# A change to a kernel

A Trainium2 kernel in raw Bass. Each change is traced through the code before it is run; then its result is given, and at the end why.

## The inputs

From the reference program:

~~~python
kernel_name = 'mk_recurrent_d1_jaxref_r8_9c4b99'
~~~

The reference program's inputs, by name, type and shape:

~~~text
L0_attn_u: float32 [2, 1024, 512]
L0_attn_Lambda_ri: float32 [64, 2]
L0_attn_p_ri: float32 [64, 2]
L0_attn_q_ri: float32 [64, 2]
L0_attn_Vc_ri: float32 [64, 64, 2]
L0_attn_Ct_ri: float32 [1, 64, 2]
L0_attn_Bp: float32 [64, 1]
L0_attn_D: float32 [1]
L0_attn_log_step: float32 [1]
L0_ffn_w1: float32 [1376, 512]
L0_ffn_w3: float32 [1376, 512]
L0_ffn_w2: float32 [512, 1376]
L0_ffn_lora_A1: float32 [16, 512]
L0_ffn_lora_B1: float32 [1376, 16]
L0_ffn_lora_A3: float32 [16, 512]
L0_ffn_lora_B3: float32 [1376, 16]
L0_ffn_lora_A2: float32 [16, 1376]
L0_ffn_lora_B2: float32 [512, 16]
~~~

## The kernel

This version passes the check below. Parts that the changes do not touch are left out, as marked.

~~~python
from contextlib import ExitStack
import numpy as np
import concourse.bass as bass
from concourse import mybir
ALU = mybir.AluOpType
ACT = mybir.ActivationFunctionType
F32 = mybir.dt.float32
F32R = mybir.dt.float32r
P = 128
D = 512
HID = 1376
R = 16
LORA_SCALE = 2.0
ROWS = 2048
NS = 64
BLK = 512
NBLK = ROWS // BLK
RT = BLK // P
DC = D // P
HT = (HID + P - 1) // P
EPS = 1e-5
COS, MASK, SIGN, MINUS_HALF, EULER, MINUS_ONE, EPSILON, EYE = 0, 4, 6, 7, 9, 10, 14, 16
MINUS_LOG_STEP, TWO_OVER_STEP, MINUS_RE, MINUS_IM = 0, 1, 2, 3
def hs(j):
    return min(P, HID - j * P)
PAIRED_FROM = 3
def group(t):
    if t < PAIRED_FROM:
        return t, hs(t)
    t0 = t - (t - PAIRED_FROM) % 2
    return t0, hs(t0) + hs(t0 + 1)
def group_end(t):
    return t if t < PAIRED_FROM else group(t)[0] + 1
def part_chunks(t):
    if t < PAIRED_FROM:
        return range(DC)
    h = t - group(t)[0]
    return range(h * DC // 2, (h + 1) * DC // 2)
def part_cols(t):
    return len(part_chunks(t)) * group(t)[1]
LINE = 256
def tile_units(t0):
    return -(-group(t0)[1] * 4 // LINE) * LINE // 4
def w13_starts():
    at, top = {}, 0
    for t0 in sorted({group(t)[0] for t in range(HT)}):
        for kind in (1, 3):
            at[kind, t0] = top
            top += 2 * DC * tile_units(t0) * 4
    return at, top
W13_AT, W13_BYTES = w13_starts()
PART_AT = [sum(part_cols(u) for u in range(t)) for t in range(HT)]
ST_COLS = 2 * D + HID
MV_COLS = 2 * HID + D
LORA_COLS = ST_COLS + MV_COLS
A_COL = {1: 0, 3: D, 2: 2 * D}
B_COL = {1: ST_COLS, 3: ST_COLS + HID, 2: ST_COLS + 2 * HID}
FIRST_COLS = {1: 2 * D, 3: 2 * D + 2 * P, 2: 2 * D + 5 * P}
LORA_FIRST = 3 * D + 5 * P
LANES_ST, LANES_MV = ST_COLS * R // P, MV_COLS * R // P
STACK = ((1, 0), (0, 1), (0, 0))
STACK_STEP = P // R
PLAIN = {1: 1, 3: 1, 2: 0}
A_FIRST = {1: 0, 3: D, 2: 2 * D + 4 * P}
FOLD_FIRST = [(1, 0), (3, 0), (1, 1), (3, 1), (2, 0)]
def folds(place, j):
    if j == 0 or j == HT - 1:
        return []
    if j == 1:
        return {"gate": [(1, 2)], "up": [(3, 2), (1, 3)], "down": [(2, 1), (3, 3)]}[place]
    if place == "down":
        return [(2, j)] if j < HT - 2 else [(2, HT - 2), (2, HT - 1)]
    return [(1 if place == "gate" else 3, j + 2)] if j < HT - 2 else []
FOLDS = FOLD_FIRST + [f for j in range(HT) for p in ("gate", "up", "down") for f in folds(p, j)]
FOLD_NO = {f: n for n, f in enumerate(FOLDS)}
POOL_LO = [(3, 1), (1, 3), (3, 3), (3, 4)]
DVE_LO = [f for f in FOLDS if f not in POOL_LO]
NORM_AT_FIRST = {(HT - 1, "up"): (0,), (HT - 1, "down"): (1,), "out": (2, 3)}
SPLIT_AT_FIRST = {(HT - 1, "down"): (0,), "out": (1, 2, 3)}
NORM_AT = {(5, "down"): (0,), (6, "down"): (1,), (7, "down"): (2,), (8, "down"): (3,), "out": ()}
SPLIT_AT = {(6, "down"): (0,), (7, "down"): (1,), (8, "down"): (2,), (9, "down"): (3,), "out": ()}
MOMENTS_AT_FIRST = {(4, "down"): (0,), (5, "down"): (1,), (6, "down"): (2, 3)}
MOMENTS_AT = {(r, "down"): (r,) for r in range(RT)}
RECIPROCAL_AT = [(2, "down"), (3, "down")]
KAPPA_AT, KROW_AT = (5, "gate"), (6, "down")
TOEPLITZ_AT = (8, "up")
# ... lines 87 to 96 left out
def spare_table():
    table, count = {}, [0, 0]
    for n, use in enumerate(spare_uses()):
        table[use] = (n % 2, count[n % 2])
        count[n % 2] += 1
    for c in (0, 1):
        table["conv", 0, c] = (c, count[c])
    return table
SPARE = spare_table()
def spare(b, use, first):
    if first:
        return SPARE[use]
    bank, n = SPARE["conv", 0, use[2]]
    return bank, n + b
def s4_constants():
    L = D
# ... lines 113 to 115 left out
    half = np.pi * l / L
# ... lines 117 to 121 left out
    powers = np.tile([-0.5, -0.5, np.e, -1.0, -1.0, -1.0, -1.0, EPS, EPS], (P, 1))
# ... lines 123 to 129 left out
def build(nc, x, xT, w1, w3, w2, lora, lora_st, lora_mv, s4_lanes, s4_vc, s4_bp, s4_scalars, trig, lanes, dft, outT):
    ctx = ExitStack()
    with ctx:
        base = (nc.sbuf_base + 63) // 64 * 64
        def at(name, shape, off, dt=F32):
            return nc.alloc_sbuf_tensor_at(name, shape, dt, offset=base + off)
        top = [0]
        def put(name, shape, dt=F32, line=32):
            off = (top[0] + line - 1) // line * line
            top[0] = off + int(np.prod(shape[1:])) * 4
            return at(name, shape, off, dt)
# ... lines 141 to 149 left out
        xn_off = top[0]
        xn = put("xn", [P, RT, D])
        g = put("g", [P, BLK])
        tz = put("tz", [P, D])
        lane_c = put("lane_c", [P, EYE + P])
        lane_d = put("lane_d", [P, 8])
        stats = put("stats", [P, 2, 6])
        moments = put("moments", [P, 4, 2])
        scales = put("scales", [P, 2, RT])
        bp_sb = put("bp_sb", [NS, 1])
        scal = put("scal", [P, 2])
        small = put("small", [P, 4])
        bvec = put("bvec", [P, 2])
        vmat = put("vmat", [P, 8])
        vtmp = put("vtmp", [P, 16])
        kap = put("kap", [P, 4, 8])
        cplx = put("cplx", [P, 12, 4])
        coef = put("coef", [P, 4])
        assert base + top[0] <= nc.sbuf_usable_end
        xnt = at("normal_rows", [P, 2, 2, DC, BLK], xt_off)
        raw = at("raw", [P, 6, BLK], xt_off + 2 * DC * BLK * 4)
        lr = at("lora_first", [R, LORA_FIRST], W13_AT[1, 7])
        spread = at("lora_spread", [P, LANES_ST + LANES_MV], W13_AT[3, 3])
        spread_hl = at("lora_spread_split", [P, 2, LANES_ST + LANES_MV], W13_AT[1, 5], F32R)
        s4_tile = 5
        top[0] = w2f_off + s4_tile * 2 * D * 4
        trig_sb = put("trig_sb", [P, 2, D])
        den_re = put("den_re", [P, D])
# ... lines 178 to 193 left out
        k_dram = nc.dram_tensor("k_scratch", [P, P + D], F32, kind="Internal")
        scales_dram = nc.dram_tensor("scales_scratch", [2, BLK], F32, kind="Internal")
        def bank(name):
            return ctx.enter_context(nc.psum_tensor(name, [P, BLK], F32))
        h1, h3 = bank("h1"), bank("h3")
# ... lines 199 to 201 left out
        OUT_ORDER = (3, 2, 1, 0)
        def sem(name):
            return ctx.enter_context(nc.semaphore(name))
        x_in = [sem(f"x_in{i}") for i in range(RT)]
        rows_in = [sem(f"rows_in{i}") for i in range(2)]
        raw_in = [sem(f"raw_in{i}") for i in range(6)]
        lora_in, const_in = sem("lora_in"), sem("const_in")
        spread_in, stack_in, stack_cleared = sem("spread_in"), sem("stack_in"), sem("stack_cleared")
        s4_in, bvec_in, dft_in = sem("s4_in"), sem("bvec_in"), sem("dft_in")
        res0_in, res_in = sem("res0_in"), sem("res_in")
        scale_rows_in, tz_in = sem("scale_rows_in"), sem("tz_in")
        out_done, scales_stored, k_stored = sem("out_done"), sem("scales_stored"), sem("k_stored")
        stats_done, stats_seen, moments_ready = sem("stats_done"), sem("stats_seen"), sem("moments_ready")
        eps_added, rstd_ready, shift_step, shift_ready = map(sem, ("eps_added", "rstd_ready", "shift_step", "shift_ready"))
        xn_ready, xt_turned = sem("xn_ready"), sem("xt_turned")
        scaled, normed = sem("scaled"), sem("normed")
        xhi_done, xlo_done = sem("xhi_done"), sem("xlo_done")
        fold_ready, fold_added, whi_done = sem("fold_ready"), sem("fold_added"), sem("whi_done")
        wlo_done, wlo_pool = sem("wlo_done"), sem("wlo_pool")
        spread_hi, spread_lo = sem("spread_hi"), sem("spread_lo")
        spare_free = [sem("spare_free0"), sem("spare_free1")]
        h1_ready, h3_ready, silu_done, g_done = map(sem, ("h1_ready", "h3_ready", "silu_done", "g_done"))
        ghi_done, glo_done, g_used = map(sem, ("ghi_done", "glo_done", "g_used"))
        g_cleared, table_loaded = sem("g_cleared"), sem("table_loaded")
        conv_ready, f_ready, gate_done, conv_used, res_done = map(
            sem, ("conv_ready", "f_ready", "gate_done", "conv_used", "res_done"))
        small_ready, den_ready, mag_ready, inv_ready, res_ready = map(
            sem, ("small_ready", "den_ready", "mag_ready", "inv_ready", "res_ready"))
# ... lines 230 to 235 left out
        def w13_tile(kind, j, hl):
            t0 = group(j)[0]
            n = DC * tile_units(t0)
            s = W13_AT[kind, t0] // 4 + hl * n
            u = (j - t0) * P
            return w13[:, s:s + n].rearrange("p (c u) -> p c u", c=DC)[:, :, u:u + P]
        def folded(kind, j, hl):
            if kind == 2:
                return w2f[0:hs(j), j, hl, :]
            t0, units = group(j)
            n = DC * tile_units(t0)
            s = W13_AT[kind, t0] // 4 + hl * n
            chunks = part_chunks(j)
            return w13[:, s:s + n].rearrange("p (c u) -> p c u", c=DC)[:, chunks[0]:chunks[-1] + 1, 0:units]
        def raw_slot(kind, j):
            return (kind - 1) * 2 + j % 2
        def raw_tile(kind, j):
            s = raw_slot(kind, j)
            if kind == 2:
                return raw[0:hs(j), s, :]
            return raw[:, s, 0:part_cols(j)].rearrange("p (c u) -> p c u", u=group(j)[1])
        def fold_cols(kind, j):
            return D if kind == 2 else part_cols(j)
        def wait_split(eng, kind, j):
            if (kind, j) in POOL_LO:
                eng.wait_ge(wlo_pool, POOL_LO.index((kind, j)) + 1)
            else:
                eng.wait_ge(wlo_done, DVE_LO.index((kind, j)) + 1)
        def resid(par, c):
            return xres[:, bass.ds(par * half_res + c * BLK, BLK)]
        def row_tile(b, r):
            if isinstance(b, int) and b < 2:
                return (xn, rows_1)[b][:, r, :]
            return rows_next[:, r % 2, :]
        def wait_residual(eng, b):
            if isinstance(b, int) and b == 0:
                eng.wait_ge(res0_in, 16)
            else:
                eng.wait_ge(res_in, 16 * b)
        def wait_group(eng, kind, j):
            for t in range(group(j)[0], group_end(j) + 1):
                wait_split(eng, kind, t)
        block = ctx.enter_context(nc.Block())
        @block.sync
        def _(sync):
            def load_rows(b, pair):
                src = x[bass.ds(b * BLK, BLK), :].rearrange("(p r) d -> p r d", r=RT)[:, 2 * pair:2 * pair + 2, :]
                if isinstance(b, int) and b < 2:
                    dst = rows_1[:, 2 * pair:2 * pair + 2, :]
                else:
                    sync.wait_ge(stats_done, b * RT + 2 * pair)
                    dst = rows_next[:, :, :]
                sync.dma_start(dst, src).then_inc(rows_in[pair], 16)
            def spread_scales(b):
                sync.wait_ge(shift_ready, (b + 1) * (RT // 2))
                sync.dma_start(scales_dram[:, :].rearrange("k (p r) -> p k r", r=RT), scales[:, :, :]) \
                    .then_inc(scales_stored, 16)
                sync.wait_ge(scales_stored, 16 * b)
                row = bass.AP(tensor=scales_dram, offset=0, ap=[[0, P], [BLK, 2], [1, BLK]])
                sync.dma_start(scale_rows[:, :, :], row).then_inc(scale_rows_in, 16)
            def load_raw(kind, j):
                if j >= 2:
                    wait_split(sync, kind, j - 2)
                if kind == 2:
                    src = w2[j * P:j * P + hs(j), :]
                else:
                    src = (w1 if kind == 1 else w3)[:, PART_AT[j]:PART_AT[j] + part_cols(j)]
                s = raw_slot(kind, j)
                dst = raw[0:hs(j), s, :] if kind == 2 else raw[:, s, 0:part_cols(j)]
                sync.dma_start(dst, src).then_inc(raw_in[s], 16)
            def load_residual(b, par):
                dst = xres[:, bass.ds(par * half_res, DC * BLK)].rearrange("p (c r) -> p c r", c=DC)
                src = xT[:, :, bass.ds(b * BLK, BLK)]
                sync.dma_start(dst, src).then_inc(res0_in if isinstance(b, int) and b == 0 else res_in, 16)
            def store(b, par):
                for n, c in enumerate(OUT_ORDER):
                    sync.wait_ge(res_done, b * DC + n + 1)
                    sync.dma_start(outT[c * P:(c + 1) * P, bass.ds(b * BLK, BLK)], resid(par, c)).then_inc(out_done, 16)
            def load_tile(r):
                sync.dma_start(xn[:, r, :], x[r * P:(r + 1) * P, :]).then_inc(x_in[r], 16)
            load_tile(0)
            sync.dma_start(lr[:, :], lora).then_inc(lora_in, 16)
            load_tile(1)
            sync.dma_start(lane_c[:, :], lanes).then_inc(const_in, 16)
            load_raw(1, 0)
            load_tile(2)
            load_tile(3)
            load_raw(3, 0)
            sync.dma_start(spread[:, 0:LANES_ST], lora_st).then_inc(spread_in, 16)
            sync.dma_start(spread[:, LANES_ST:LANES_ST + LANES_MV], lora_mv).then_inc(spread_in, 16)
            for kind, j in FOLD_FIRST[2:]:
                load_raw(kind, j)
            sync.dma_start(lane_d[:, :], s4_lanes).then_inc(s4_in, 16)
            sync.dma_start(scal[:, :], s4_scalars.to_broadcast([P, 2])).then_inc(s4_in, 16)
# ... lines 330 to 334 left out
            sync.wait_ge(spread_lo, 1)
            sync.wait_ge(stack_cleared, 2)
            for n, (st, mv) in enumerate(STACK):
                for hl, cols, lane_cols in ((st, slice(0, ST_COLS), slice(0, LANES_ST)),
                                            (mv, slice(ST_COLS, LORA_COLS), slice(LANES_ST, LANES_ST + LANES_MV))):
                    sync.dma_start(lst[n:P:STACK_STEP, cols].bitcast(F32).rearrange("r (k c) -> r k c", k=P // R),
                                   spread_hl[:, hl, lane_cols].bitcast(F32)).then_inc(stack_in, 16)
            early = [(1, 2), (3, 2), (1, 3), (3, 3)]
            for kind, j in early:
# ... lines 344 to 349 left out
            load_rows(1, 1)
            sync.wait_ge(xt_turned, RT)
            load_residual(1, 1)
            for kind, j in later[6:]:
# ... lines 354 to 368 left out
        def _(act):
            def fold_hi(kind, j):
                act.wait_ge(fold_added, FOLD_NO[kind, j] + 1)
                if (kind, j) == (1, rows_tile):
                    act.wait_ge(stats_done, 2 * RT)
                nc.scalar.copy(folded(kind, j, 0), raw_tile(kind, j)).then_inc(whi_done, 1)
            def rows_hi(r):
                act.wait_ge(xt_turned, r + 1)
                nc.scalar.copy(xt[:, 0, 0, :, r * P:(r + 1) * P],
                               f[r][:, :].rearrange("p (c u) -> p c u", c=DC)).then_inc(xhi_done, 1)
            def next_hi(b, c, par):
                act.wait_ge(normed, (b - 1) * DC + c + 1)
                nc.scalar.copy(xt[:, par, 0, c, :], xnt[:, par, 1, c, :]).then_inc(xhi_done, 1)
            def hidden(b, j):
                t = b * HT + j
                act.wait_ge(h1_ready, t + 1)
                if not (isinstance(b, int) and t == 0):
                    act.wait_ge(glo_done, t)
                nc.scalar.activation(g[:, :], h1[:, :], ACT.Silu).then_inc(silu_done, 1)
            def hidden_hi(b, j):
                t = b * HT + j
                act.wait_ge(g_done, t + 1)
                if j > 0:
                    act.wait_ge(g_used, b * (HT - 1) + j)
                elif not isinstance(b, int) or b > 0:
                    act.wait_ge(f_ready, b * DC)
                nc.scalar.copy(ghl[:, 0, :], g[:, :]).then_inc(ghi_done, 1)
            def rows_norm(r):
                act.wait_ge(shift_ready, r // 2 + 1)
                nc.scalar.activation(xn[:, r, :], xn[:, r, :], ACT.Identity, bias=scales[:, 1, r:r + 1],
                                     scale=scales[:, 0, r:r + 1]).then_inc(xn_ready, 1)
            def out_gate(b):
                for n, c in enumerate(OUT_ORDER):
                    e = b * DC + n
                    act.wait_ge(f_ready, e + 1)
                    if n >= 2 or not isinstance(b, int) or b > 0:
                        act.wait_ge(res_done, e - 1)
                    nc.scalar.activation(gate[:, n % 2, :], f[c][:, :], ACT.Silu).then_inc(gate_done, 1)
            def body(b, par_next, first, last):
                norm_at = NORM_AT_FIRST if first else NORM_AT
                for j in range(HT):
                    for place in ("gate", "up", "down"):
                        if place == "gate" and not (first and j == 0):
                            hidden(b, j)
                        if first:
                            for kind, t in folds(place, j):
                                fold_hi(kind, t)
                        if place == "up":
                            hidden_hi(b, j)
                        for c in () if last else norm_at.get((j, place), ()):
                            next_hi(b + 1, c, par_next)
                        if first and (j, place) == (1, "gate"):
                            act.wait_ge(s4_in, 16 * 3)
                            act.wait_ge(small_ready, 1)
                            for out, trig_row, n in ((den_re, 1, MINUS_RE), (den_im, 1, MINUS_IM), (res, 0, TWO_OVER_STEP)):
                                nc.scalar.activation(out[:, :], trig_sb[:, trig_row, :], ACT.Identity,
                                                     scale=small[:, n:n + 1]).then_inc(den_ready, 1)
                        if first and (j, place) == KAPPA_AT:
                            act.wait_ge(kappa_ready, 1)
                            nc.scalar.copy(kap[:, :, :], sp[SPARE[("kappa",)][0]][:, 0:32].rearrange("p (c k) -> p c k", c=4)) \
                                .then_inc(kappa_copied, 1)
                            act.wait_ge(kappa_copied, 1)
                            act.sem_inc(spare_free[SPARE[("kappa",)][0]], 1)
                        if first and (j, place) == KROW_AT:
                            act.wait_ge(krow_ready, 1)
                            nc.scalar.copy(even_odd[:, :, :],
                                           sp[SPARE[("krow",)][0]][:, :].rearrange("p (a t) -> p a t", a=2)) \
                                .then_inc(krow_copied, 1)
                            act.wait_ge(krow_copied, 1)
                            act.sem_inc(spare_free[SPARE[("krow",)][0]], 1)
                        if first and (j, place) == TOEPLITZ_AT:
                            act.wait_ge(tz_in, 16)
                            nc.scalar.copy(tzs[:, 0, :], tz[:, :]).then_inc(tz_hi, 1)
                for c in () if last else norm_at["out"]:
                    next_hi(b + 1, c, par_next)
                out_gate(b)
            act.wait_ge(g_cleared, 1)
            nc.scalar.activation(g[:, P:P + 1], g[:, 0:1], ACT.Silu).then_inc(table_loaded, 1)
            nc.scalar.copy(lst[:, ST_COLS:LORA_COLS], g[:, 0:1].to_broadcast([P, MV_COLS])).then_inc(stack_cleared, 1)
            rows_norm(0)
            rows_norm(1)
            fold_hi(1, 0)
            rows_hi(0)
            rows_hi(1)
            rows_norm(2)
            rows_norm(3)
            fold_hi(3, 0)
            rows_hi(2)
            rows_hi(3)
            act.wait_ge(spread_in, 32)
            nc.scalar.copy(spread_hl[:, 0, :], spread[:, :]).then_inc(spread_hi, 1)
            fold_hi(1, 1)
            hidden(0, 0)
            fold_hi(3, 1)
            fold_hi(2, 0)
            act.wait_ge(b_ready, 1)
            nc.scalar.copy(bvec[:, :], sp[SPARE[("B",)][0]][:, 0:2]).then_inc(b_copied, 1)
            act.wait_ge(b_copied, 1)
            act.sem_inc(spare_free[SPARE[("B",)][0]], 1)
            body(0, 1, True, False)
            with act.Fori(1, NBLK - 1) as b:
                body(b, (b + 1) % 2, False, False)
            body(NBLK - 1, None, False, True)
        @block.vector
        def _(dve):
            def fold_add(kind, j):
                n = FOLD_NO[kind, j]
                bk = SPARE["fold", (kind, j)][0]
                dve.wait_ge(raw_in[raw_slot(kind, j)], 16 * (j // 2 + 1))
                dve.wait_ge(fold_ready, n + 1)
                rt = raw_tile(kind, j)
                low = sp[bk][0:rt.shape[0], 0:fold_cols(kind, j)]
                if kind != 2:
                    low = low.rearrange("p (c u) -> p c u", u=group(j)[1])
                nc.vector.scalar_tensor_tensor(out=rt, in0=low,
                                               scalar=LORA_SCALE, in1=rt, op0=ALU.mult, op1=ALU.add) \
                    .then_inc(fold_added, 1)
                dve.wait_ge(fold_added, n + 1)
                dve.sem_inc(spare_free[bk], 1)
            def fold_lo(kind, j):
                if (kind, j) in POOL_LO:
                    return
                dve.wait_ge(whi_done, FOLD_NO[kind, j] + 1)
                nc.vector.tensor_tensor(folded(kind, j, 1), raw_tile(kind, j), folded(kind, j, 0).bitcast(F32),
                                        ALU.subtract).then_inc(wlo_done, 1)
            def rows_moments(b, r):
                i = b * RT + r
                if isinstance(b, int) and b == 0:
                    dve.wait_ge(x_in[r], 16)
                else:
                    dve.wait_ge(rows_in[r // 2], 16 * b)
                nc.vector.bn_stats(stats[:, r % 2, :], row_tile(b, r)).then_inc(stats_done, 1)
                dve.wait_ge(stats_done, i + 1)
                dve.sem_inc(stats_seen, 1)
                nc.vector.bn_aggr(moments[:, r, :], stats[:, r % 2, :]).then_inc(moments_ready, 1)
            def rows_lo(r):
                dve.wait_ge(xhi_done, r + 1)
                nc.vector.tensor_tensor(xt[:, 0, 1, :, r * P:(r + 1) * P],
                                        f[r][:, :].rearrange("p (c u) -> p c u", c=DC),
                                        xt[:, 0, 0, :, r * P:(r + 1) * P].bitcast(F32),
                                        ALU.subtract).then_inc(xlo_done, 1)
            def next_shift(b, c, par):
                dve.wait_ge(scaled, (b - 1) * DC + c + 1)
                part = xnt[:, par, 1, c, :]
                nc.vector.tensor_tensor(part, part, scale_rows[:, 1, :], ALU.add).then_inc(normed, 1)
            def next_lo(b, c, par):
                dve.wait_ge(xhi_done, b * DC + c + 1)
                nc.vector.tensor_tensor(xt[:, par, 1, c, :], xnt[:, par, 1, c, :],
                                        xt[:, par, 0, c, :].bitcast(F32), ALU.subtract).then_inc(xlo_done, 1)
            def hidden_mul(b, j):
                t = b * HT + j
                dve.wait_ge(silu_done, t + 1)
                dve.wait_ge(h3_ready, t + 1)
                nc.vector.tensor_tensor(g[:, :], g[:, :], h3[:, :], ALU.mult).then_inc(g_done, 1)
            def hidden_lo(b, j):
                t = b * HT + j
                dve.wait_ge(ghi_done, t + 1)
                nc.vector.tensor_tensor(ghl[:, 1, :], g[:, :], ghl[:, 0, :].bitcast(F32),
                                        ALU.subtract).then_inc(glo_done, 1)
            def out_sum(b, par):
                for n, c in enumerate(OUT_ORDER):
                    e = b * DC + n
                    dve.wait_ge(gate_done, e + 1)
                    dve.wait_ge(conv_ready, e + 1)
                    nc.vector.tensor_tensor(gate[:, n % 2, :], gate[:, n % 2, :], conv[c][:, :], ALU.mult) \
                        .then_inc(conv_used, 1)
                    dve.wait_ge(conv_used, e + 1)
                    if c < 2:
                        dve.sem_inc(spare_free[c], 1)
                    wait_residual(dve, b)
                    nc.vector.tensor_tensor(resid(par, c), resid(par, c), gate[:, n % 2, :], ALU.add) \
                        .then_inc(res_done, 1)
            def body(b, par, par_next, first, last):
                norm_at = NORM_AT_FIRST if first else NORM_AT
                split_at = SPLIT_AT_FIRST if first else SPLIT_AT
                moments_at = MOMENTS_AT_FIRST if first else MOMENTS_AT
                late = []
                for j in range(HT):
                    for place in ("gate", "up", "down"):
                        if place == "up" and not (first and j == 0):
                            hidden_mul(b, j)
                        if first:
                            now = folds(place, j)
                            for f_ in late:
                                fold_lo(*f_)
                            for f_ in now:
                                fold_add(*f_)
                            for f_ in now[:-1]:
                                fold_lo(*f_)
                            late = now[-1:]
                        if place == "up":
                            hidden_lo(b, j)
                        if first and (j, place) in RECIPROCAL_AT:
                            n = RECIPROCAL_AT.index((j, place))
                            dve.wait_ge(mag_ready, 1)
                            part = mag[:, n * D // len(RECIPROCAL_AT):(n + 1) * D // len(RECIPROCAL_AT)]
                            nc.vector.reciprocal(part, part).then_inc(inv_ready, 1)
                        for c in () if last else norm_at.get((j, place), ()):
                            next_shift(b + 1, c, par_next)
                        for c in () if last else split_at.get((j, place), ()):
                            next_lo(b + 1, c, par_next)
                        for r in () if last else moments_at.get((j, place), ()):
                            rows_moments(b + 1, r)
                if not last:
                    for c in norm_at["out"]:
                        next_shift(b + 1, c, par_next)
                    for c in split_at["out"]:
                        next_lo(b + 1, c, par_next)
                out_sum(b, par)
            nc.vector.memset(g[:, 0:P], 0.0).then_inc(g_cleared, 1)
            rows_moments(0, 0)
            rows_moments(0, 1)
            rows_moments(0, 2)
            fold_add(1, 0)
            rows_moments(0, 3)
            fold_lo(1, 0)
            rows_lo(0)
            rows_lo(1)
            fold_add(3, 0)
            fold_lo(3, 0)
            rows_lo(2)
            rows_lo(3)
            fold_add(1, 1)
            fold_lo(1, 1)
            fold_add(3, 1)
            fold_lo(3, 1)
            hidden_mul(0, 0)
            fold_add(2, 0)
            fold_lo(2, 0)
            body(0, 0, 1, True, False)
            with dve.Fori(1, NBLK - 1) as b:
                body(b, b % 2, (b + 1) % 2, False, False)
            body(NBLK - 1, (NBLK - 1) % 2, None, False, True)
        @block.tensor
        def _(pe):
            def take(b, use, first):
                bk, n = spare(b, use, first)
                if not isinstance(n, int) or n > 0:
                    pe.wait_ge(spare_free[bk], n)
                return sp[bk]
            def fold(kind, j):
                bankt = take(0, ("fold", (kind, j)), True)
                plain = j <= PLAIN[kind]
                a, bc = (A_FIRST[kind], FIRST_COLS[kind]) if plain else (A_COL[kind], B_COL[kind])
                fac = lr if plain else lst
                if (kind, j) == (1, PLAIN[1] + 1):
                    pe.wait_ge(stack_in, 2 * len(STACK) * 16)
                if kind == 2:
                    mm = pe.matmul(bankt[0:hs(j), :], fac[:, a + j * P:a + j * P + hs(j)], fac[:, bc:bc + D],
                                   start=True, stop=True)
                else:
                    t0, units = group(j)
                    for n, c in enumerate(part_chunks(j)):
                        mm = pe.matmul(bankt[:, n * units:(n + 1) * units], fac[:, a + c * P:a + (c + 1) * P],
                                       fac[:, bc + t0 * P:bc + t0 * P + units], start=True, stop=True)
                mm.then_inc(fold_ready, 1)
            def turn_rows(r):
                pe.wait_ge(xn_ready, r + 1)
                for c in range(DC):
                    mm = pe.transpose(f[r][:, c * P:(c + 1) * P], xn[:, r, c * P:(c + 1) * P], lane_c[:, EYE:EYE + P])
                mm.then_inc(xt_turned, 1)
            def three(out, w, m, start, stop):
                pe.matmul(out, w[1], m[0], start=start, stop=False)
                pe.matmul(out, w[0], m[1], start=False, stop=False)
                return pe.matmul(out, w[0], m[0], start=False, stop=stop)
            def hidden(b, par, j, kind, out, rows=slice(0, BLK)):
                for c in range(DC):
                    if j == 0 and kind == 1 and not (isinstance(b, int) and b == 0):
                        pe.wait_ge(xlo_done, b * DC + c + 1)
                    mm = three(out[:, rows], [w13_tile(kind, j, hl)[:, c, :] for hl in (0, 1)],
                               [xt[:, par, hl, c, rows] for hl in (0, 1)], c == 0, c == DC - 1)
                return mm
            def keep_busy(n):
                for _ in range(n):
                    pe.matmul(h1[:, 0:P], g[:, 0:P], g[:, 0:P], start=True, stop=True)
            def start():
                lo, hi = slice(0, BLK // 2), slice(BLK // 2, BLK)
                pe.wait_ge(g_cleared, 1)
                keep_busy(7)
                pe.wait_ge(lora_in, 16)
                fold(1, 0)
                fold(3, 0)
                keep_busy(1)
                pe.wait_ge(const_in, 16)
                turn_rows(0)
                turn_rows(1)
                keep_busy(2)
                pe.wait_ge(whi_done, 1)
                pe.wait_ge(xhi_done, RT // 2)
                for c in range(DC):
                    pe.matmul(h1[:, lo], w13_tile(1, 0, 0)[:, c, :], xt[:, 0, 0, c, lo], start=(c == 0), stop=False)
                wait_split(pe, 1, 0)
                pe.wait_ge(xlo_done, RT // 2)
                for c in range(DC):
                    pe.matmul(h1[:, lo], w13_tile(1, 0, 1)[:, c, :], xt[:, 0, 0, c, lo], start=False, stop=False)
                    pe.matmul(h1[:, lo], w13_tile(1, 0, 0)[:, c, :], xt[:, 0, 1, c, lo], start=False, stop=(c == DC - 1))
                turn_rows(2)
                turn_rows(3)
                wait_split(pe, 3, 0)
                hidden(0, 0, 0, 3, h3, lo)
                fold(1, 1)
                pe.wait_ge(xlo_done, RT)
                hidden(0, 0, 0, 1, h1, hi).then_inc(h1_ready, 1)
                fold(3, 1)
                hidden(0, 0, 0, 3, h3, hi).then_inc(h3_ready, 1)
                fold(2, 0)
                bankt = take(0, ("B",), True)
                pe.wait_ge(bvec_in, 32)
                for ri in range(2):
                    mm = pe.matmul(bankt[:, ri:ri + 1], vc_sb[:, ri * P:(ri + 1) * P], bp_sb[:, :], start=True, stop=True)
                mm.then_inc(b_ready, 1)
            def down_wait(b, j):
                t = b * HT + j
                pe.wait_ge(ghi_done, t + 1)
                pe.wait_ge(glo_done, t + 1)
                if j == 0 and (not isinstance(b, int) or b > 0):
                    pe.wait_ge(gate_done, b * DC)
            def down_chunk(j, c):
                return three(f[c][:, :], [w2f[:, j, hl, c * P:(c + 1) * P] for hl in (0, 1)],
                             [ghl[:, hl, :] for hl in (0, 1)], j == 0, j == HT - 1)
            def down(b, j):
                down_wait(b, j)
                for c in range(DC):
                    mm = down_chunk(j, c)
                mm.then_inc(g_used, 1)
# ... lines 694 to 725 left out
            def body(b, par, first):
                if first:
                    start()
                for j in range(1 if first else 0, HT):
                    t = b * HT + j
                    if first:
                        wait_group(pe, 1, j)
                    if j > 0:
                        pe.wait_ge(silu_done, t)
                    else:
                        pe.wait_ge(conv_used, (b - 1) * DC + 1)
                    if first and j == HT - 1:
                        pe.wait_ge(pads_cleared, 3)
                    hidden(b, par, j, 1, h1).then_inc(h1_ready, 1)
                    if first:
                        extras(j, "gate")
                    if first:
                        wait_group(pe, 3, j)
                    if j > 0:
                        pe.wait_ge(g_done, t)
                    else:
                        pe.wait_ge(conv_used, (b - 1) * DC + 2)
                    hidden(b, par, j, 3, h3).then_inc(h3_ready, 1)
                    if first:
                        extras(j, "up")
                    if j > 0:
                        if first:
                            wait_split(pe, 2, j - 1)
                        down(b, j - 1)
                    if first:
                        extras(j, "down")
                if first:
                    pe.wait_ge(tz_lo, 1)
                    wait_split(pe, 2, HT - 1)
                for n, c in enumerate(OUT_ORDER):
                    if n < DC - 1:
                        convolve(b, par, c, first)
                    if n == 0:
                        down_wait(b, HT - 1)
                    down_chunk(HT - 1, c).then_inc(f_ready, 1)
                    if n == DC - 1:
                        convolve(b, par, c, first)
# ... lines 768 to 771 left out
        def _(pool):
            steps = [0]
            def then(ins):
                steps[0] += 1
                ins.then_inc(s4_step, 1)
                pool.wait_ge(s4_step, steps[0])
            def ts(out, a, scalar, op):
                return nc.gpsimd.tensor_scalar(out, a, scalar, None, op)
            def tt(out, a, c, op):
                return nc.gpsimd.tensor_tensor(out, a, c, op)
            def rows_rstd(b, r):
                two, n = slice(r, r + 2), b * (RT // 2) + r // 2 + 1
                pool.wait_ge(moments_ready, b * RT + r + 2)
                tt(scales[:, 0, two], moments[:, two, 1], lane_c[:, EPSILON:EPSILON + 2], ALU.add).then_inc(eps_added, 1)
                pool.wait_ge(eps_added, n)
                tt(scales[:, 0, two], scales[:, 0, two], lane_c[:, MINUS_HALF:MINUS_HALF + 2], ALU.pow) \
                    .then_inc(rstd_ready, 1)
                pool.wait_ge(rstd_ready, n)
                tt(scales[:, 1, two], moments[:, two, 0], scales[:, 0, two], ALU.mult).then_inc(shift_step, 1)
                pool.wait_ge(shift_step, n)
                tt(scales[:, 1, two], scales[:, 1, two], lane_c[:, MINUS_ONE:MINUS_ONE + 2], ALU.mult) \
                    .then_inc(shift_ready, 1)
            def next_scale(b, par):
                pool.wait_ge(scale_rows_in, 16 * b)
                pool.wait_ge(res_in, 16 * b)
                for c in range(DC):
                    tt(xnt[:, par, 1, c, :], resid(par, c), scale_rows[:, 0, :], ALU.mult).then_inc(scaled, 1)
            nc.gpsimd.memset(lst[:, 0:ST_COLS].bitcast(F32), 0.0).then_inc(stack_cleared, 1)
            pool.wait_ge(const_in, 16)
            for r in range(0, RT, 2):
                rows_rstd(0, r)
            def fold_lo(kind, j):
                pool.wait_ge(whi_done, FOLD_NO[kind, j] + 1)
                tt(folded(kind, j, 1), raw_tile(kind, j), folded(kind, j, 0).bitcast(F32), ALU.subtract) \
                    .then_inc(wlo_pool, 1)
                pool.wait_ge(wlo_pool, POOL_LO.index((kind, j)) + 1)
            pool.wait_ge(spread_hi, 1)
            tt(spread_hl[:, 1, :], spread[:, :], spread_hl[:, 0, :].bitcast(F32), ALU.subtract).then_inc(spread_lo, 1)
            pool.wait_ge(spread_lo, 1)
            fold_lo(3, 1)
            pool.wait_ge(s4_in, 16 * 3)
            then(ts(small[:, MINUS_LOG_STEP:MINUS_LOG_STEP + 1], scal[:, 1:2], -1.0, ALU.mult))
            then(tt(small[:, TWO_OVER_STEP:TWO_OVER_STEP + 1], lane_c[:, EULER:EULER + 1],
                    small[:, MINUS_LOG_STEP:MINUS_LOG_STEP + 1], ALU.pow))
            then(ts(small[:, TWO_OVER_STEP:TWO_OVER_STEP + 1], small[:, TWO_OVER_STEP:TWO_OVER_STEP + 1], 2.0, ALU.mult))
            then(ts(small[:, MINUS_RE:MINUS_IM + 1], lane_d[:, 0:2], -1.0, ALU.mult))
            pool.sem_inc(small_ready, 1)
            pool.wait_ge(den_ready, 3)
            then(tt(den_im[:, :], den_im[:, :], res[:, :], ALU.add))
            then(tt(mag[:, :], den_re[:, :], den_re[:, :], ALU.mult))
            then(tt(res[:, :], den_im[:, :], den_im[:, :], ALU.mult))
            tt(mag[:, :], mag[:, :], res[:, :], ALU.add).then_inc(mag_ready, 1)
            for kind, j in POOL_LO[1:]:
                fold_lo(kind, j)
            then(ts(vtmp[:, 0:1], lane_d[:, 3:4], lane_c[:, SIGN:SIGN + 1], ALU.mult))
            then(ts(vtmp[:, 1:2], lane_d[:, 5:6], lane_c[:, SIGN:SIGN + 1], ALU.mult))
            pool.wait_ge(b_copied, 1)
            v = vmat[:, :].rearrange("p (k r) -> p k r", r=2)
            for ui, (ua, ub) in enumerate([(lane_d[:, 4:5], vtmp[:, 1:2]), (lane_d[:, 2:3], vtmp[:, 0:1])]):
# ... lines 831 to 849 left out
            def cmul(re, im, a, c, t0, t1):
                then(tt(t0, a[0], c[0], ALU.mult))
                then(tt(t1, a[1], c[1], ALU.mult))
                then(tt(re, t0, t1, ALU.subtract))
                then(tt(t0, a[0], c[1], ALU.mult))
                then(tt(t1, a[1], c[0], ALU.mult))
                then(tt(im, t0, t1, ALU.add))
# ... lines 857 to 875 left out
            tt(coef[:, 0:2], q[8][:, 0:2], q[0][:, 0:2], ALU.subtract).then_inc(coef_ready, 1)
            tt(coef[:, 2:4], q[1][:, 0:2], q[9][:, 2:4], ALU.add).then_inc(coef_ready, 1)
            then(nc.gpsimd.memset(krow[:, 0:P], 0.0))
            pool.wait_ge(krow_copied, 1)
            then(tt(krow[:, P:P + D // 2], even_odd[:, 0, :], even_odd[:, 1, :], ALU.add))
            then(tt(krow[:, P + D - 1:P + D // 2 - 1:-1], even_odd[:, 0, :], even_odd[:, 1, :], ALU.subtract))
            tt(krow[:, P:P + 1], krow[:, P:P + 1], scal[:, 0:1], ALU.add).then_inc(krow_done, 1)
            pool.wait_ge(krow_done, 1)
            pool.dma_start(k_dram[:, :], krow[:, :]).then_inc(k_stored, 16)
            pool.wait_ge(k_stored, 16)
            shifted = bass.AP(tensor=k_dram, offset=P, ap=[[P + D - 1, P], [1, D]])
            pool.dma_start(tz[:, :], shifted).then_inc(tz_in, 16)
            pool.wait_ge(xn_ready, RT)
            rows_rstd(1, 0)
            pool.wait_ge(tz_hi, 1)
# ... lines 891 to 893 left out
            for kind in (1, 3):
                s, n = W13_AT[kind, t0] // 4, 2 * DC * tile_units(t0)
                pad = w13[:, s:s + n].rearrange("p (q u) -> p q u", q=2 * DC)[:, :, units:2 * P]
                nc.gpsimd.memset(pad.bitcast(F32), 0.0).then_inc(pads_cleared, 1)
                pool.wait_ge(pads_cleared, kind // 2 + 1)
            nc.gpsimd.memset(w2f[hs(HT - 1):P, HT - 1, :, :].bitcast(F32), 0.0).then_inc(pads_cleared, 1)
            pool.wait_ge(pads_cleared, 3)
            pool.wait_ge(wlo_done, len(DVE_LO))
# ... lines 902 to 907 left out
def kernel(L0_attn_u, L0_attn_Lambda_ri, L0_attn_p_ri, L0_attn_q_ri, L0_attn_Vc_ri, L0_attn_Ct_ri, L0_attn_Bp,
# ... lines 909 to 915 left out
    def turned_tiles(w):
        wt = _np.asarray(w).T.reshape(DC, P, HID)
        parts = [wt[part_chunks(t)[0]:part_chunks(t)[-1] + 1, :, group(t)[0] * P:group(t)[0] * P + group(t)[1]]
                 for t in range(HT)]
        return _np.concatenate([p_.transpose(1, 0, 2).reshape(P, -1) for p_ in parts], axis=1)
# ... lines 921 to 946 left out
    args = [nc.dram_tensor(f"{k}_dram", a.shape, _mybir.dt.from_np(a.dtype), kind="ExternalInput").ap()
            for k, a in arrays.items()]
    args.append(nc.dram_tensor("outT_dram", (D, ROWS), F32, kind="ExternalOutput").ap())
# ... lines 950 to 953 left out
~~~

## The check

Each version is built for the chip and then run in the instruction-level simulator with its race detector on. The run must end, and the outputs must be finite and agree with the reference within bounds. A version can fail by a data race, a semaphore race, a deadlock, NaN or inf, wrong values, a read of memory that it has not written, or a refusal by the build. The simulator fills memory that was never written with NaN and refuses most reads of bytes that still belong to an earlier tile.

## Change 1, to the kernel above

~~~diff
--- before.py
+++ after.py
@@ -73,7 +73,7 @@
     return [(1 if place == "gate" else 3, j + 2)] if j < HT - 2 else []
 FOLDS = FOLD_FIRST + [f for j in range(HT) for p in ("gate", "up", "down") for f in folds(p, j)]
 FOLD_NO = {f: n for n, f in enumerate(FOLDS)}
-POOL_LO = [(3, 1), (1, 3), (3, 3), (3, 4)]
+POOL_LO = [(3, 0), (3, 1), (1, 3), (3, 3), (3, 4)]
 DVE_LO = [f for f in FOLDS if f not in POOL_LO]
 NORM_AT_FIRST = {(HT - 1, "up"): (0,), (HT - 1, "down"): (1,), "out": (2, 3)}
 SPLIT_AT_FIRST = {(HT - 1, "down"): (0,), "out": (1, 2, 3)}
@@ -159,6 +159,7 @@
         bp_sb = put("bp_sb", [NS, 1])
         scal = put("scal", [P, 2])
         small = put("small", [P, 4])
+        half = put("half", [P, 1])
         bvec = put("bvec", [P, 2])
         vmat = put("vmat", [P, 8])
         vtmp = put("vtmp", [P, 16])
@@ -168,7 +169,7 @@
         assert base + top[0] <= nc.sbuf_usable_end
         xnt = at("normal_rows", [P, 2, 2, DC, BLK], xt_off)
         raw = at("raw", [P, 6, BLK], xt_off + 2 * DC * BLK * 4)
-        lr = at("lora_first", [R, LORA_FIRST], W13_AT[1, 7])
+        lr = at("lora_first", [P, LORA_FIRST], W13_AT[1, 7])
         spread = at("lora_spread", [P, LANES_ST + LANES_MV], W13_AT[3, 3])
         spread_hl = at("lora_spread_split", [P, 2, LANES_ST + LANES_MV], W13_AT[1, 5], F32R)
         s4_tile = 5
@@ -213,6 +214,8 @@
         out_done, scales_stored, k_stored = sem("out_done"), sem("scales_stored"), sem("k_stored")
         stats_done, stats_seen, moments_ready = sem("stats_done"), sem("stats_seen"), sem("moments_ready")
         eps_added, rstd_ready, shift_step, shift_ready = map(sem, ("eps_added", "rstd_ready", "shift_step", "shift_ready"))
+        first_eps, first_rstd, first_shift = sem("first_eps"), sem("first_rstd"), sem("first_shift")
+        half_set, factors_cleared = sem("half_set"), sem("factors_cleared")
         xn_ready, xt_turned = sem("xn_ready"), sem("xt_turned")
         scaled, normed = sem("scaled"), sem("normed")
         xhi_done, xlo_done = sem("xhi_done"), sem("xlo_done")
@@ -287,7 +290,7 @@
                     dst = rows_next[:, :, :]
                 sync.dma_start(dst, src).then_inc(rows_in[pair], 16)
             def spread_scales(b):
-                sync.wait_ge(shift_ready, (b + 1) * (RT // 2))
+                sync.wait_ge(shift_ready, b * (RT // 2))
                 sync.dma_start(scales_dram[:, :].rearrange("k (p r) -> p k r", r=RT), scales[:, :, :]) \
                     .then_inc(scales_stored, 16)
                 sync.wait_ge(scales_stored, 16 * b)
@@ -314,11 +317,10 @@
             def load_tile(r):
                 sync.dma_start(xn[:, r, :], x[r * P:(r + 1) * P, :]).then_inc(x_in[r], 16)
             load_tile(0)
-            sync.dma_start(lr[:, :], lora).then_inc(lora_in, 16)
-            load_tile(1)
+            load_raw(1, 0)
             sync.dma_start(lane_c[:, :], lanes).then_inc(const_in, 16)
-            load_raw(1, 0)
-            load_tile(2)
+            sync.wait_ge(factors_cleared, 2)
+            sync.dma_start(lr[0:R, :], lora).then_inc(lora_in, 16)
             load_tile(3)
             load_raw(3, 0)
             sync.dma_start(spread[:, 0:LANES_ST], lora_st).then_inc(spread_in, 16)
@@ -394,7 +396,7 @@
                     act.wait_ge(f_ready, b * DC)
                 nc.scalar.copy(ghl[:, 0, :], g[:, :]).then_inc(ghi_done, 1)
             def rows_norm(r):
-                act.wait_ge(shift_ready, r // 2 + 1)
+                act.wait_ge(first_shift, r + 1)
                 nc.scalar.activation(xn[:, r, :], xn[:, r, :], ACT.Identity, bias=scales[:, 1, r:r + 1],
                                      scale=scales[:, 0, r:r + 1]).then_inc(xn_ready, 1)
             def out_gate(b):
@@ -442,29 +444,31 @@
                 for c in () if last else norm_at["out"]:
                     next_hi(b + 1, c, par_next)
                 out_gate(b)
+            for r in (1, 2):
+                act.dma_start(xn[:, r, :], x[r * P:(r + 1) * P, :]).then_inc(x_in[r], 16)
             act.wait_ge(g_cleared, 1)
             nc.scalar.activation(g[:, P:P + 1], g[:, 0:1], ACT.Silu).then_inc(table_loaded, 1)
             nc.scalar.copy(lst[:, ST_COLS:LORA_COLS], g[:, 0:1].to_broadcast([P, MV_COLS])).then_inc(stack_cleared, 1)
             rows_norm(0)
             rows_norm(1)
+            rows_hi(0)
             fold_hi(1, 0)
-            rows_hi(0)
             rows_hi(1)
+            act.wait_ge(spread_in, 32)
+            nc.scalar.copy(spread_hl[:, 0, :], spread[:, :]).then_inc(spread_hi, 1)
+            fold_hi(3, 0)
             rows_norm(2)
+            fold_hi(1, 1)
             rows_norm(3)
-            fold_hi(3, 0)
+            fold_hi(3, 1)
             rows_hi(2)
             rows_hi(3)
-            act.wait_ge(spread_in, 32)
-            nc.scalar.copy(spread_hl[:, 0, :], spread[:, :]).then_inc(spread_hi, 1)
-            fold_hi(1, 1)
-            hidden(0, 0)
-            fold_hi(3, 1)
             fold_hi(2, 0)
             act.wait_ge(b_ready, 1)
             nc.scalar.copy(bvec[:, :], sp[SPARE[("B",)][0]][:, 0:2]).then_inc(b_copied, 1)
             act.wait_ge(b_copied, 1)
             act.sem_inc(spare_free[SPARE[("B",)][0]], 1)
+            hidden(0, 0)
             body(0, 1, True, False)
             with act.Fori(1, NBLK - 1) as b:
                 body(b, (b + 1) % 2, False, False)
@@ -501,6 +505,10 @@
                 dve.wait_ge(stats_done, i + 1)
                 dve.sem_inc(stats_seen, 1)
                 nc.vector.bn_aggr(moments[:, r, :], stats[:, r % 2, :]).then_inc(moments_ready, 1)
+            def rows_first(r):
+                rows_moments(0, r)
+                dve.wait_ge(moments_ready, r + 1)
+                nc.vector.tensor_scalar(scales[:, 0, r:r + 1], moments[:, r, 1:2], EPS, None, ALU.add).then_inc(first_eps, 1)
             def rows_lo(r):
                 dve.wait_ge(xhi_done, r + 1)
                 nc.vector.tensor_tensor(xt[:, 0, 1, :, r * P:(r + 1) * P],
@@ -576,25 +584,24 @@
                         next_lo(b + 1, c, par_next)
                 out_sum(b, par)
             nc.vector.memset(g[:, 0:P], 0.0).then_inc(g_cleared, 1)
-            rows_moments(0, 0)
-            rows_moments(0, 1)
-            rows_moments(0, 2)
+            nc.vector.memset(lr[:, 0:LORA_FIRST // 2], 0.0).then_inc(factors_cleared, 1)
+            rows_first(0)
+            rows_first(1)
+            rows_first(2)
             fold_add(1, 0)
-            rows_moments(0, 3)
+            rows_first(3)
+            fold_add(3, 0)
+            rows_lo(0)
             fold_lo(1, 0)
-            rows_lo(0)
             rows_lo(1)
-            fold_add(3, 0)
-            fold_lo(3, 0)
+            fold_add(1, 1)
+            fold_add(3, 1)
+            fold_lo(1, 1)
+            fold_add(2, 0)
             rows_lo(2)
             rows_lo(3)
-            fold_add(1, 1)
-            fold_lo(1, 1)
-            fold_add(3, 1)
-            fold_lo(3, 1)
+            fold_lo(2, 0)
             hidden_mul(0, 0)
-            fold_add(2, 0)
-            fold_lo(2, 0)
             body(0, 0, 1, True, False)
             with dve.Fori(1, NBLK - 1) as b:
                 body(b, b % 2, (b + 1) % 2, False, False)
@@ -644,39 +651,37 @@
             def start():
                 lo, hi = slice(0, BLK // 2), slice(BLK // 2, BLK)
                 pe.wait_ge(g_cleared, 1)
-                keep_busy(7)
+                keep_busy(11)
                 pe.wait_ge(lora_in, 16)
                 fold(1, 0)
-                fold(3, 0)
-                keep_busy(1)
                 pe.wait_ge(const_in, 16)
                 turn_rows(0)
+                fold(3, 0)
                 turn_rows(1)
-                keep_busy(2)
+                fold(1, 1)
+                fold(3, 1)
                 pe.wait_ge(whi_done, 1)
                 pe.wait_ge(xhi_done, RT // 2)
                 for c in range(DC):
                     pe.matmul(h1[:, lo], w13_tile(1, 0, 0)[:, c, :], xt[:, 0, 0, c, lo], start=(c == 0), stop=False)
+                fold(2, 0)
+                turn_rows(2)
                 wait_split(pe, 1, 0)
                 pe.wait_ge(xlo_done, RT // 2)
                 for c in range(DC):
                     pe.matmul(h1[:, lo], w13_tile(1, 0, 1)[:, c, :], xt[:, 0, 0, c, lo], start=False, stop=False)
                     pe.matmul(h1[:, lo], w13_tile(1, 0, 0)[:, c, :], xt[:, 0, 1, c, lo], start=False, stop=(c == DC - 1))
-                turn_rows(2)
                 turn_rows(3)
-                wait_split(pe, 3, 0)
-                hidden(0, 0, 0, 3, h3, lo)
-                fold(1, 1)
-                pe.wait_ge(xlo_done, RT)
-                hidden(0, 0, 0, 1, h1, hi).then_inc(h1_ready, 1)
-                fold(3, 1)
-                hidden(0, 0, 0, 3, h3, hi).then_inc(h3_ready, 1)
-                fold(2, 0)
                 bankt = take(0, ("B",), True)
                 pe.wait_ge(bvec_in, 32)
                 for ri in range(2):
                     mm = pe.matmul(bankt[:, ri:ri + 1], vc_sb[:, ri * P:(ri + 1) * P], bp_sb[:, :], start=True, stop=True)
                 mm.then_inc(b_ready, 1)
+                wait_split(pe, 3, 0)
+                hidden(0, 0, 0, 3, h3, lo)
+                pe.wait_ge(xlo_done, RT)
+                hidden(0, 0, 0, 1, h1, hi).then_inc(h1_ready, 1)
+                hidden(0, 0, 0, 3, h3, hi).then_inc(h3_ready, 1)
             def down_wait(b, j):
                 t = b * HT + j
                 pe.wait_ge(ghi_done, t + 1)
@@ -780,7 +785,7 @@
             def tt(out, a, c, op):
                 return nc.gpsimd.tensor_tensor(out, a, c, op)
             def rows_rstd(b, r):
-                two, n = slice(r, r + 2), b * (RT // 2) + r // 2 + 1
+                two, n = slice(r, r + 2), (b - 1) * (RT // 2) + r // 2 + 1
                 pool.wait_ge(moments_ready, b * RT + r + 2)
                 tt(scales[:, 0, two], moments[:, two, 1], lane_c[:, EPSILON:EPSILON + 2], ALU.add).then_inc(eps_added, 1)
                 pool.wait_ge(eps_added, n)
@@ -796,10 +801,19 @@
                 pool.wait_ge(res_in, 16 * b)
                 for c in range(DC):
                     tt(xnt[:, par, 1, c, :], resid(par, c), scale_rows[:, 0, :], ALU.mult).then_inc(scaled, 1)
+            nc.gpsimd.memset(lr[:, LORA_FIRST // 2:LORA_FIRST], 0.0).then_inc(factors_cleared, 1)
+            pool.wait_ge(factors_cleared, 1)
             nc.gpsimd.memset(lst[:, 0:ST_COLS].bitcast(F32), 0.0).then_inc(stack_cleared, 1)
+            pool.wait_ge(stack_cleared, 1)
+            nc.gpsimd.memset(half[:, :], -0.5).then_inc(half_set, 1)
+            pool.wait_ge(half_set, 1)
+            for r in range(RT):
+                pool.wait_ge(first_eps, r + 1)
+                tt(scales[:, 0, r:r + 1], scales[:, 0, r:r + 1], half[:, :], ALU.pow).then_inc(first_rstd, 1)
+                pool.wait_ge(first_rstd, r + 1)
+                nc.gpsimd.tensor_scalar(scales[:, 1, r:r + 1], moments[:, r, 0:1], scales[:, 0, r:r + 1], -1.0,
+                                        ALU.mult, ALU.mult).then_inc(first_shift, 1)
             pool.wait_ge(const_in, 16)
-            for r in range(0, RT, 2):
-                rows_rstd(0, r)
             def fold_lo(kind, j):
                 pool.wait_ge(whi_done, FOLD_NO[kind, j] + 1)
                 tt(folded(kind, j, 1), raw_tile(kind, j), folded(kind, j, 0).bitcast(F32), ALU.subtract) \
@@ -808,6 +822,7 @@
             pool.wait_ge(spread_hi, 1)
             tt(spread_hl[:, 1, :], spread[:, :], spread_hl[:, 0, :].bitcast(F32), ALU.subtract).then_inc(spread_lo, 1)
             pool.wait_ge(spread_lo, 1)
+            fold_lo(3, 0)
             fold_lo(3, 1)
             pool.wait_ge(s4_in, 16 * 3)
             then(ts(small[:, MINUS_LOG_STEP:MINUS_LOG_STEP + 1], scal[:, 1:2], -1.0, ALU.mult))
@@ -821,7 +836,7 @@
             then(tt(mag[:, :], den_re[:, :], den_re[:, :], ALU.mult))
             then(tt(res[:, :], den_im[:, :], den_im[:, :], ALU.mult))
             tt(mag[:, :], mag[:, :], res[:, :], ALU.add).then_inc(mag_ready, 1)
-            for kind, j in POOL_LO[1:]:
+            for kind, j in POOL_LO[2:]:
                 fold_lo(kind, j)
             then(ts(vtmp[:, 0:1], lane_d[:, 3:4], lane_c[:, SIGN:SIGN + 1], ALU.mult))
             then(ts(vtmp[:, 1:2], lane_d[:, 5:6], lane_c[:, SIGN:SIGN + 1], ALU.mult))
~~~

### Trace

1. The hunks, in order.
   - `POOL_LO` gains `(3, 0)`, so `DVE_LO` loses it.
   - `half` [P,1] is added.
   - `lr` grows from R to P partitions at the same offset.
   - Five semaphores are added: `first_eps`, `first_rstd`, `first_shift`, `half_set`, `factors_cleared`.
   - `spread_scales` waits for `b * (RT // 2)`.
   - Sync loads are reordered, and `lr[0:R]` waits for `factors_cleared` 2. Row tiles 1 and 2 move to the Act queue.
   - `rows_norm` waits on `first_shift`; the Act prologue is reordered.
   - DVE gains `rows_first` and a half memset of `lr`; its prologue is reordered.
   - PE `start` is reordered.
   - `rows_rstd` counts from block 1.
   - Pool gains memsets, waits, the per-row scale loop and `fold_lo(3, 0)`; its later loop takes `POOL_LO[2:]`.

2. Split counters. `DVE_LO` now begins (1,0), (1,1), (2,0). DVE runs `fold_lo(1, 0)`, `fold_lo(1, 1)`, `fold_lo(2, 0)`, giving `wlo_done` 1, 2, 3. Pool runs (3,0), (3,1), then the slice from index 2, so `wlo_pool` 1 and 2 match their indices. `wait_split` uses both lists by lookup. The counts agree.

3. Is `lr` overlaid on anything live? Its row is 2176*4 = 8704 bytes, from `W13_AT[1, 7]`; that tile is 2*4*256*4 = 8192 bytes, so 512 bytes reach into (3,7), as before. `spread_hl` takes 2*708*4 = 5664 of the 8192 bytes at (1,5). The new partitions 16 to 127 are zeroed by DVE (columns 0 to 1087) and Pool (1088 to 2175). The DMA of rows 0 to 15 follows `sync.wait_ge(factors_cleared, 2)`, which needs both memsets, and PE follows `lora_in`. All 128 contraction rows are written before `fold(1, 0)`, and the added rows contribute zero. The fold writes of tile 7 come after the plain folds on PE. The placement of `rows_1` is left out.

4. Scales for block 0. DVE waits `moments_ready` r+1, then writes `scales[:, 0, r]` = var + EPS. Pool waits `first_eps` r+1, raises it to `half` = -0.5 (written, then `half_set` waited), waits `first_rstd`, and writes mean * rstd * -1. The pointer scalar and the immediate are both fp32. Act waits `first_shift` r+1. For r = 0, 2 and 3 the thresholds are 1, 3 and 4, each from one producer. Values match the earlier formula.

5. Scales for block 1. `n` = (1-1)*2 + 0 + 1 = 1, the first `eps_added`; for r = 2 it is 2. `spread_scales(1)` waits 2; block 3 waits 6. Overwriting `scales` follows `xn_ready` 4. DVE overwrites `moments[:, 0]` only at (4,"down"), after a chain through `xhi_done`, `xt_turned`, `xn_ready` and `first_shift`. This is ordered.

6. Row loads. Sync now loads tiles 0 and 3, Act tiles 1 and 2, each on its own `x_in[r]`, waited at 16 before DVE reads. The Trainium skill's DMA page makes the full 16 the landing signal, so the change of queue costs nothing in correctness.

7. Can the reordered prologues wait in a circle?
   - PE: fold(1,0) needs `lora_in`, which needs both memsets, each first or second on its engine. fold(1,1) needs bank 0 released by `fold_add(1, 0)`; fold(3,1) needs bank 1 released by `fold_add(3, 0)`.
   - DVE: `rows_lo(0)` needs `rows_hi(0)`, needing only turn 0 and norm 0. `fold_lo(1, 1)` needs `whi_done` 3, so Act must pass `spread_in`, `fold_hi(3, 0)`, `rows_norm(2)` and `fold_hi(1, 1)`, whose inputs come earlier.
   - `fold_add(2, 0)` needs PE past `xhi_done` 2, already met. `rows_lo(3)` needs turn 3, which needs `wlo_done` 1 and `xlo_done` 2, both earlier on DVE.
   - PE `wait_split(3, 0)` needs `wlo_pool` 1, after Pool's loop of four rows and the spread split; neither depends on h3.
   - `hidden(0, 0)` on Act sits after the B copy, and PE issues B before finishing h1.
   No cycle in the printed lines; the order of `spare_uses` is left out.

8. h1 low is started by c == 0, and between its matmuls PE writes only f[2] and a spare bank; f[3] comes later. The high half starts after low stopped, so the clear of bits by a start over the bank, as the Trainium skill's PSUM page gives it, loses no open sum. h3 likewise. B reuses bank 1 after `fold_add(3, 1)`; Act reads it after `b_ready`. No two engines meet in one bank.

9. Remaining semaphore waits with several producers. `spread_in`, `s4_in` and `bvec_in` are waited at their full totals. `spare_free` is raised by DVE and Act, but each next use of a bank waits for the prior count, so its increments are chained.

10. The new Pool opening is:
    `nc.gpsimd.memset(lr[:, LORA_FIRST // 2:LORA_FIRST], 0.0).then_inc(factors_cleared, 1)` then `pool.wait_ge(factors_cleared, 1)`.
    DVE also runs `nc.vector.memset(lr[:, 0:LORA_FIRST // 2], 0.0).then_inc(factors_cleared, 1)`. Does anything order the two increments? DVE has only the `g` memset in front and waits on nothing; Pool waits on nothing. So value 1 may come from DVE while Pool's memset is in flight, or from Pool. The threshold is 1 of a total of 2, and two different increments can meet it.

11. The second wait: `memset(lst...).then_inc(stack_cleared, 1)` and then `pool.wait_ge(stack_cleared, 1)`. Act raises the same semaphore after its broadcast copy into `lst[:, ST_COLS:LORA_COLS]`, gated only by `g_cleared`. Act and Pool are unordered here too; Act's increment can satisfy Pool's wait. Before the change the only printed wait on `stack_cleared` was Sync's 2, the total, which is unambiguous.

12. Does data suffer from the early pass? Pool next touches `lst`, then `half`, neither in `lr`; Sync still needs 2 of each semaphore. Values stay right; the fault is in what each wait of 1 proves.

13. Weighing. Data ordering, values, block-1 counts and progress hold in the printed lines. The ambiguous waits at the head of Pool's stream are met on every run before any output, and the check includes semaphore races. The forecast is a report on `factors_cleared`, with `stack_cleared` the same fault behind it; the remaining doubt is whether the detector objects where no data depends on the wait.

Verdict before the run: it fails with a semaphore race (chance of passing: 30 in 100).

### Result

The version failed with a semaphore race.

~~~text
SemaphoreRace: Pool (I-2787) waits for semaphore $138 factors_cleared >= 1, which can be met by Pool (I-2785) (incremented it to 1) and also by DVE (I-789) (incremented it to 2): on hardware the wait may pass after either.
~~~

## Trying a fix

Steps 10 and 11: Pool's `factors_cleared >= 1` (I-2787) can be met by its own I-2785 or DVE's I-789, and `stack_cleared >= 1` likewise by Act. This repair leaves only total waits. No later Pool line needs either early proof, so dropping both beats adding semaphores.

~~~diff
--- before.py
+++ after.py
@@ -803,7 +803,5 @@
                     tt(xnt[:, par, 1, c, :], resid(par, c), scale_rows[:, 0, :], ALU.mult).then_inc(scaled, 1)
             nc.gpsimd.memset(lr[:, LORA_FIRST // 2:LORA_FIRST], 0.0).then_inc(factors_cleared, 1)
-            pool.wait_ge(factors_cleared, 1)
             nc.gpsimd.memset(lst[:, 0:ST_COLS].bitcast(F32), 0.0).then_inc(stack_cleared, 1)
-            pool.wait_ge(stack_cleared, 1)
             nc.gpsimd.memset(half[:, :], -0.5).then_inc(half_set, 1)
             pool.wait_ge(half_set, 1)
~~~

Both semaphores keep only Sync's waits for 2, their totals, so every increment is counted. The Pool memsets of `lr`, `lst` and `half` write separate tiles, and `half` keeps its own wait. Counts and space are unchanged. The remaining risk is a fault that the early stop hid, likely in left-out lines such as the placement of `rows_1` against the taller `lr`; the printed waits make that the smaller chance. Chance of passing: 80 in 100.

The patched version passed the check.

The run confirms that no printed Pool line needed the two dropped waits; it was in the simulator, the patched version not having been run on a chip. The patch cures the ambiguity: each wait left on either semaphore asks for its total of 2. It gives up Pool's hold between its opening memsets, which write separate tiles, and keeps the rest of the change. The deletion of the `stack_cleared` wait was not tested alone.

## Why change 1 failed

The rule comes from the message: a wait that different, unordered increments can meet is refused. Sync's `wait_ge(factors_cleared, 2)` needs both increments and is unambiguous. Before the change `factors_cleared` did not exist, and the only printed wait on `stack_cleared` was Sync's, for the total.

By the code, a chip is not harmed: after the early pass Pool writes `lst` and `half`, neither of which depends on the `lr` memsets, and the DMA into `lr[0:R, :]` still follows both. Only the checker objects.

The trace in hindsight. Step 10 decided the case and holds. Recounted and right: 8704 bytes for `lr` against 8192 for the tile, 5664 for `spread_hl`, the `wlo_pool` and `wlo_done` indices, and the block 1 counts.

Step 11's second fault has the same shape but was not run on its own; the patched version no longer has that wait. The result settles step 13's doubt: the checker objects even where no data depends on the wait.

Step 7 is wrong in saying that `rows_hi(0)` needs only turn 0 and norm 0: `rows_norm(1)` stands before it on Act, so it also waits for `first_shift` 2. That wait closes no circle, since `rows_first(1)` comes before `rows_lo(0)` on DVE. Step 9's totals for `s4_in` and `bvec_in` rest in part on loads in left-out lines.

Step 7 left open the bank order of the left-out `spare_uses`, on which step 8's bank reuse also rests, and step 3 left open the place of `rows_1`. The patched version, which keeps those orders, supports them in the simulator only.

To carry over. When work such as a buffer clear is split over two engines that raise one semaphore, check every wait on it: a threshold below the total that either engine's increment can meet, with the increments unordered, names neither producer, even when the wait stands on one of the producing engines.
